# Expert phase: which engine copies the first-layer expert weights into the working tile, and the order of ScalarE's work per tile

A Trainium2 kernel in raw Bass, reviewed for correctness before it was run.

## The reference

~~~python
import numpy as np
import jax
import jax.numpy as jnp
def _softmax(x, axis=-1):
    return jax.nn.softmax(x, axis=axis)
def _gelu(x):
    return jax.nn.gelu(x, approximate=True)
def _silu(x):
    return jax.nn.silu(x)
def _sigmoid(x):
    return jax.nn.sigmoid(x)
def _layernorm(x, axis=-1, eps=1e-05):
    m = jnp.mean(x, axis=axis, keepdims=True)
    v = jnp.var(x, axis=axis, keepdims=True)
    return (x - m) / jnp.sqrt(v + eps)
def _scatter_add(tgt, idx, src, axis=0):
    return tgt.at[idx].add(src)
def _segment_sum(src, seg, n):
    return jax.ops.segment_sum(src, seg, n)
kernel_name = 'mk_flamingo_gated_d2_seqx_r4_bf2016'
def setup_inputs(seed: int=0):
    np.random.seed(seed)
    _w = jnp.asarray
    def _rec_inputs():
        import jax
        import jax.numpy as jnp
        _rk = jax.random.key(seed)
        x = -0.0002928 + 1 * jax.random.normal(jax.random.fold_in(_rk, 1), (16, 256, 256), jnp.float32)
        _lenS = 256 - jax.random.randint(jax.random.fold_in(_rk, 7), (16,), 0, max(1, 256 // 4) + 1, jnp.int32)
        _lenS2 = 77 - jax.random.randint(jax.random.fold_in(_rk, 8), (16,), 0, max(1, 77 // 4) + 1, jnp.int32)
        _ctx_1024P = jax.random.normal(jax.random.fold_in(_rk, 11), (16, 16, 256), jnp.float32)
        _ctx_1024c = jax.random.dirichlet(jax.random.fold_in(_rk, 511), 0.3 * jnp.ones((16,), jnp.float32), (16, 77))
        _ctx_1024t = jnp.einsum('bsk,bkd->bsd', _ctx_1024c, _ctx_1024P)
        _ctx_1024t = _ctx_1024t * jax.lax.rsqrt(jnp.mean(jnp.square(_ctx_1024t)) + 1e-12) * 0.953939
        ctx_1024 = -1.39393e-06 + 0.999914 * (_ctx_1024t + 0.3 * jax.random.normal(jax.random.fold_in(_rk, 611), (16, 77, 256), jnp.float32))
        _validS = jnp.arange(256)[None, :] < _lenS[:, None]
        _validS2 = jnp.arange(77)[None, :] < _lenS2[:, None]
        _causal = jnp.tril(jnp.ones((256, 256), dtype=bool))
        mask_BxSxS2_ff0 = jnp.where(jnp.ones((16, 256, 77), dtype=bool), 0.0, -1000000000.0).astype(jnp.float32)
        _g = jax.random.normal(jax.random.fold_in(_rk, 9001), (2, 2), jnp.float32)
        _g = jnp.sign(_g) * jnp.maximum(jnp.abs(_g), 1.0) + (_g == 0) * 1.0
        g_xattn = _g[0]
        g_ffn = _g[1]
        return (x, ctx_1024, mask_BxSxS2_ff0, g_xattn, g_ffn)
    x, ctx_1024, mask_BxSxS2_ff0, g_xattn, g_ffn = _rec_inputs()
    def _L0_xattn_setup():
        import jax, jax.numpy as jnp
        import numpy as np
        HEADS = 16
        MASK_VAL = 1000000000000.0
        key = jax.random.key(seed)
        ks = jax.random.split(key, 6)
        B, S, F = (2, 512, 256)
        scale = 1.0 / np.sqrt(F)
        return {'attend_from': jax.random.normal(ks[0], (B, S, F), jnp.float32), 'attend_to': jax.random.normal(ks[1], (B, S, F), jnp.float32), 'w_q': jax.random.normal(ks[2], (F, F), jnp.float32) * scale, 'b_q': jnp.zeros((F,), jnp.float32), 'w_kv': jax.random.normal(ks[3], (F, 2 * F), jnp.float32) * scale, 'b_kv': jnp.zeros((2 * F,), jnp.float32), 'w_out': jax.random.normal(ks[4], (F, F), jnp.float32) * scale, 'b_out': jnp.zeros((F,), jnp.float32)}
    _L0_xattn_all = _L0_xattn_setup()
    _L0_xattn_in = {k: v for k, v in _L0_xattn_all.items() if k in ('w_q', 'b_q', 'w_kv', 'b_kv', 'w_out', 'b_out')}
    del _L0_xattn_all
    def _L0_ffn_setup():
        import jax, jax.numpy as jnp
        import numpy as np
        E, H, I = (8, 256, 1024)
        B, S = (4, 512)
        key = jax.random.key(seed)
        k0, k1, k2, k3 = jax.random.split(key, 4)
        s = 0.02
        return {'hidden_states': jax.random.normal(k0, (B, S, H), dtype=jnp.float32), 'w1': jax.random.normal(k1, (E, H, I), dtype=jnp.float32) * s, 'b1': jnp.zeros((E, I), dtype=jnp.float32), 'w2': jax.random.normal(k2, (E, I, H), dtype=jnp.float32) * s, 'b2': jnp.zeros((E, H), dtype=jnp.float32), 'wr': jax.random.normal(k3, (H, E), dtype=jnp.float32) * s, 'br': jnp.zeros((E,), dtype=jnp.float32)}
    _L0_ffn_all = _L0_ffn_setup()
    _L0_ffn_in = {k: v for k, v in _L0_ffn_all.items() if k in ('w1', 'b1', 'w2', 'b2', 'wr', 'br')}
    del _L0_ffn_all
    def _L1_xattn_setup():
        import jax, jax.numpy as jnp
        import numpy as np
        B, S, D, H = (4, 512, 256, 8)
        DEPTH = D // H
        def _split_heads(x):
            b, s, _ = x.shape
            return x.reshape(b, s, H, DEPTH).transpose(0, 2, 1, 3)
        key = jax.random.key(seed)
        ks = jax.random.split(key, 8)
        sc = 1.0 / np.sqrt(D)
        return {'q': jax.random.normal(ks[0], (B, S, D), jnp.float32), 'k': jax.random.normal(ks[1], (B, S, D), jnp.float32), 'v': jax.random.normal(ks[2], (B, S, D), jnp.float32), 'mask': jnp.zeros((B, S, S), jnp.float32), 'wq_kernel': jax.random.normal(ks[3], (D, D), jnp.float32) * sc, 'wq_bias': jnp.zeros((D,), jnp.float32), 'wk_kernel': jax.random.normal(ks[4], (D, D), jnp.float32) * sc, 'wk_bias': jnp.zeros((D,), jnp.float32), 'wv_kernel': jax.random.normal(ks[5], (D, D), jnp.float32) * sc, 'wv_bias': jnp.zeros((D,), jnp.float32)}
    _L1_xattn_all = _L1_xattn_setup()
    _L1_xattn_in = {k: v for k, v in _L1_xattn_all.items() if k in ('wq_kernel', 'wq_bias', 'wk_kernel', 'wk_bias', 'wv_kernel', 'wv_bias')}
    del _L1_xattn_all
    def _L1_ffn_setup():
        import jax, jax.numpy as jnp
        import numpy as np
        H = 256
        I = 256
        E = 8
        key = jax.random.key(seed)
        ks = jax.random.split(key, 8)
        s = 0.02
        x = jax.random.normal(ks[0], (4, 512, H), dtype=jnp.float32)
        Wg = jax.random.normal(ks[1], (H, E), dtype=jnp.float32) * s
        bg = jnp.zeros((E,), dtype=jnp.float32)
        W1 = jax.random.normal(ks[2], (E, H, I), dtype=jnp.float32) * s
        b1 = jnp.zeros((E, I), dtype=jnp.float32)
        W2 = jax.random.normal(ks[3], (E, I, H), dtype=jnp.float32) * s
        b2 = jnp.zeros((E, H), dtype=jnp.float32)
        return {'x': x, 'Wg': Wg, 'bg': bg, 'W1': W1, 'b1': b1, 'W2': W2, 'b2': b2}
    _L1_ffn_all = _L1_ffn_setup()
    _L1_ffn_in = {k: v for k, v in _L1_ffn_all.items() if k in ('Wg', 'bg', 'W1', 'b1', 'W2', 'b2')}
    del _L1_ffn_all
    return {'x': x, 'ctx_1024': ctx_1024, 'mask_BxSxS2_ff0': mask_BxSxS2_ff0, 'g_xattn': g_xattn, 'g_ffn': g_ffn, 'L0_xattn_w_q': _L0_xattn_in['w_q'], 'L0_xattn_b_q': _L0_xattn_in['b_q'], 'L0_xattn_w_kv': _L0_xattn_in['w_kv'], 'L0_xattn_b_kv': _L0_xattn_in['b_kv'], 'L0_xattn_w_out': _L0_xattn_in['w_out'], 'L0_xattn_b_out': _L0_xattn_in['b_out'], 'L0_ffn_w1': _L0_ffn_in['w1'], 'L0_ffn_b1': _L0_ffn_in['b1'], 'L0_ffn_w2': _L0_ffn_in['w2'], 'L0_ffn_b2': _L0_ffn_in['b2'], 'L0_ffn_wr': _L0_ffn_in['wr'], 'L0_ffn_br': _L0_ffn_in['br'], 'L1_xattn_wq_kernel': _L1_xattn_in['wq_kernel'], 'L1_xattn_wq_bias': _L1_xattn_in['wq_bias'], 'L1_xattn_wk_kernel': _L1_xattn_in['wk_kernel'], 'L1_xattn_wk_bias': _L1_xattn_in['wk_bias'], 'L1_xattn_wv_kernel': _L1_xattn_in['wv_kernel'], 'L1_xattn_wv_bias': _L1_xattn_in['wv_bias'], 'L1_ffn_Wg': _L1_ffn_in['Wg'], 'L1_ffn_bg': _L1_ffn_in['bg'], 'L1_ffn_W1': _L1_ffn_in['W1'], 'L1_ffn_b1': _L1_ffn_in['b1'], 'L1_ffn_W2': _L1_ffn_in['W2'], 'L1_ffn_b2': _L1_ffn_in['b2']}
def reference(x, ctx_1024, mask_BxSxS2_ff0, g_xattn, g_ffn, L0_xattn_w_q, L0_xattn_b_q, L0_xattn_w_kv, L0_xattn_b_kv, L0_xattn_w_out, L0_xattn_b_out, L0_ffn_w1, L0_ffn_b1, L0_ffn_w2, L0_ffn_b2, L0_ffn_wr, L0_ffn_br, L1_xattn_wq_kernel, L1_xattn_wq_bias, L1_xattn_wk_kernel, L1_xattn_wk_bias, L1_xattn_wv_kernel, L1_xattn_wv_bias, L1_ffn_Wg, L1_ffn_bg, L1_ffn_W1, L1_ffn_b1, L1_ffn_W2, L1_ffn_b2):
    import jax
    import jax.numpy as jnp
    def _L0_xattn_ref(attend_from, attend_to, w_q, b_q, w_kv, b_kv, w_out, b_out):
        import jax, jax.numpy as jnp
        import numpy as np
        HEADS = 16
        MASK_VAL = 1000000000000.0
        B, S, F = attend_from.shape
        H = HEADS
        d = F // H
        Z = attend_to.shape[1]
        qry = (attend_from @ w_q + b_q).reshape(B, S, H, d)
        kv = attend_to @ w_kv + b_kv
        key, val = jnp.split(kv, 2, axis=-1)
        key = key.reshape(B, Z, H, d)
        val = val.reshape(B, Z, H, d)
        logits = jnp.einsum('bshd,bzhd->bhsz', qry, key)
        mask = jnp.triu(jnp.ones((S, Z), dtype=logits.dtype)) * MASK_VAL
        logits = logits - mask
        attn = jax.nn.softmax(logits, axis=-1)
        out = jnp.einsum('bhsz,bzhd->bshd', attn, val).reshape(B, S, F)
        return out @ w_out + b_out
    def _L0_ffn_ref(hidden_states, w1, b1, w2, b2, wr, br):
        import jax, jax.numpy as jnp
        import numpy as np
        E, H, I = (8, 256, 1024)
        B, S = (4, 512)
        b, s, h = hidden_states.shape
        x = hidden_states.reshape(-1, h)
        logits = x @ wr + br
        probs = jax.nn.softmax(logits, axis=-1)
        top_p, top_i = jax.lax.top_k(probs, 2)
        gate = top_p[:, 0] / (top_p[:, 0] + top_p[:, 1])
        top1 = top_i[:, 0]
        out = jnp.zeros_like(x)
        n_experts = w1.shape[0]
        for e in range(n_experts):
            hmid = jax.nn.gelu(x @ w1[e] + b1[e], approximate=False)
            hout = hmid @ w2[e] + b2[e]
            mask = top1 == e
            out = out + jnp.where(mask[:, None], hout * gate[:, None], 0.0)
        return out.reshape(b, s, h)
    def _L1_xattn_ref(q, k, v, mask, wq_kernel, wq_bias, wk_kernel, wk_bias, wv_kernel, wv_bias):
        import jax, jax.numpy as jnp
        import numpy as np
        B, S, D, H = (4, 512, 256, 8)
        DEPTH = D // H
        def _split_heads(x):
            b, s, _ = x.shape
            return x.reshape(b, s, H, DEPTH).transpose(0, 2, 1, 3)
        qp = q @ wq_kernel + wq_bias
        kp = k @ wk_kernel + wk_bias
        vp = v @ wv_kernel + wv_bias
        qh, kh, vh = (_split_heads(qp), _split_heads(kp), _split_heads(vp))
        scale = 1.0 / jnp.sqrt(jnp.asarray(DEPTH, qh.dtype))
        scores = jnp.einsum('bhsd,bhtd->bhst', qh, kh) * scale
        scores = scores + mask[:, None, :, :] * jnp.asarray(-1000000000.0, scores.dtype)
        attn = jax.nn.softmax(scores, axis=-1)
        out = jnp.einsum('bhst,bhtd->bhsd', attn, vh)
        return out.transpose(0, 2, 1, 3).reshape(q.shape[0], q.shape[1], D)
    def _L1_ffn_ref(x, Wg, bg, W1, b1, W2, b2):
        import jax, jax.numpy as jnp
        import numpy as np
        H = 256
        I = 256
        E = 8
        B, S, Hd = x.shape
        xf = x.reshape(-1, Hd)
        logits = xf @ Wg + bg
        gates = jax.nn.softmax(logits, axis=-1)
        idx = jnp.argmax(gates, axis=-1)
        h = jax.nn.gelu(jnp.einsum('th,ehi->tei', xf, W1) + b1, approximate=False)
        y = jnp.einsum('tei,eih->teh', h, W2) + b2
        out = jnp.take_along_axis(y, idx[:, None, None], axis=1)[:, 0, :]
        return out.reshape(B, S, Hd)
    x = x + jnp.tanh(g_xattn[0]) * _L0_xattn_ref(_layernorm(x, axis=-1), ctx_1024, L0_xattn_w_q, L0_xattn_b_q, L0_xattn_w_kv, L0_xattn_b_kv, L0_xattn_w_out, L0_xattn_b_out)
    x = x + jnp.tanh(g_ffn[0]) * _L0_ffn_ref(_layernorm(x, axis=-1), L0_ffn_w1, L0_ffn_b1, L0_ffn_w2, L0_ffn_b2, L0_ffn_wr, L0_ffn_br)
    x = x + jnp.tanh(g_xattn[1]) * _L1_xattn_ref(_layernorm(x, axis=-1), ctx_1024, ctx_1024, mask_BxSxS2_ff0, L1_xattn_wq_kernel, L1_xattn_wq_bias, L1_xattn_wk_kernel, L1_xattn_wk_bias, L1_xattn_wv_kernel, L1_xattn_wv_bias)
    x = x + jnp.tanh(g_ffn[1]) * _L1_ffn_ref(_layernorm(x, axis=-1), L1_ffn_Wg, L1_ffn_bg, L1_ffn_W1, L1_ffn_b1, L1_ffn_W2, L1_ffn_b2)
    return x
_drawn_inputs = setup_inputs
def setup_inputs(seed=0):
    import zlib
    import numpy as np
    out = dict(_drawn_inputs(seed))
    spreads = {'g_ffn': (-1.0, 0.6),
     'L0_xattn_b_q': (0.0, 0.1),
     'L0_xattn_b_kv': (0.0, 0.1),
     'L0_xattn_b_out': (0.0, 0.1),
     'L0_ffn_b1': (0.0, 0.516),
     'L0_ffn_b2': (0.0, 0.1),
     'L0_ffn_br': (0.0, 0.1),
     'L1_xattn_wq_bias': (0.0, 0.398),
     'L1_xattn_wk_bias': (0.0, 0.8),
     'L1_xattn_wv_bias': (0.0, 0.1),
     'L1_ffn_bg': (0.0, 0.1),
     'L1_ffn_b1': (0.0, 0.691),
     'L1_ffn_b2': (0.0, 0.1)}
    factors = {}
    for name, (base, spread) in spreads.items():
        noise = np.random.default_rng([zlib.crc32(name.encode()), seed]).standard_normal(out[name].shape)
        drawn = base * np.exp(spread * noise) if base else spread * noise
        out[name] = jnp.asarray(drawn.astype(out[name].dtype))
    for name, factor in factors.items():
        out[name] = (out[name] * factor).astype(out[name].dtype)
    return out
~~~

## The kernel before

This version passed the check below.

Parts that the change does not touch are left out, as marked.

~~~python
from contextlib import ExitStack
import concourse.bass as bass
from concourse import mybir
ALU = mybir.AluOpType
ACT = mybir.ActivationFunctionType
F32 = mybir.dt.float32
BF16 = mybir.dt.bfloat16
I32 = mybir.dt.int32
AX = mybir.AxisListType.X
P = 128
NB, S, D, Z = 16, 256, 256, 77
NC = D // P
TPB = S // P
NT = NB * TPB
E = 8
SLOT_TILES = (NB * S + E * (P - 1)) // P
REGION = NB * S + P
MIN_TILES = NB * S // P
NROWS = E * REGION + (SLOT_TILES - MIN_TILES) * P
EPS = 1e-5
RING = 6
ROW = D + 2
HG = 4
GZ = HG * Z
# ... lines 25 to 27 left out
ATT = {
# ... lines 29 to 31 left out
HIDDEN = {0: 1024, 1: 256}
H_RING = 3
# ... lines 34 to 63 left out
def flamingo_kernel(nc, x, ctx_in, mask, g_xattn, g_ffn,
                    w_q0, b_q0, w_kv0, b_kv0, w_o0, b_o0, w1_0, b1_0, w2_0, b2_0, wr0, br0,
                    w_q1, b_q1, w_k1, b_k1, w_v1, b_v1, wr1, br1, w1_1, b1_1, w2_1, b2_1, out):
    with ExitStack() as ctx:
        def sb(name, shape, dt=F32):
            return ctx.enter_context(nc.sbuf_tensor(name, shape, dt))
        def sem(name):
            return ctx.enter_context(nc.semaphore(name))
        slots_dram = nc.dram_tensor("slot_rows", (NROWS, ROW), F32, kind="Internal").ap()
        xmid_dram = nc.dram_tensor("x_between_layers", (NB * S, D), F32, kind="Internal").ap()
        xres = sb("xres", [P, NT, ROW])
        w1sb = sb("w1sb", [P, E * NC, 1024])
        w2sb = sb("w2sb", [P, E * 8, D])
        wq, wk, wv, wo = (sb(n, [P, NC, D]) for n in ("wq", "wk", "wv", "wo"))
# ... lines 78 to 86 left out
        slot_i = sb("slot_i", [P, NT], I32)
        tile_expert = sb("tile_expert", [1, 40], I32)
        tile_row = sb("tile_row", [1, 40], I32)
        pad_row = sb("pad_row", [1, E], I32)
# ... lines 91 to 98 left out
        SCRATCH = 7184
# ... lines 100 to 134 left out
        tile_no = sb("tile_no", [1, 40])
        (f_xn, f_xT, w1_tile, f_hT, f_st, f_mv, f_veps, f_rstd, *f_rows
         ) = carve([P, D], [P, NC, P], [P, NC, 1024], [P, 8, P], [P, 6], [P, 2], [P, 1], [P, 1], *[[P, ROW]] * RING, *[[P, D]] * RING)
        xs, f_y = f_rows[0:RING], f_rows[RING:]
        b1_rows = {0: w1sb[0:E, 14, :], 1: w1sb[0:E, 0, D:2 * D]}
        b2_rows = {0: w1sb[0:96, 15, 0:D], 1: w1sb[0:96, 0, 2 * D:3 * D]}
        ps = ctx.enter_context(nc.psum_tensor("ps", [P, 8, 512], F32))
        const_loaded = sem("const_loaded")
# ... lines 143 to 147 left out
        A = {}
# ... lines 149 to 156 left out
        R = {(n, L): sem(f"r{L}_{n}") for L in (0, 1) for n in (
# ... lines 158 to 160 left out
        F = {(n, L): sem(f"f{L}_{n}") for L in (0, 1) for n in (
            ["stats_done", "rstd_done", "x_done", "xT_ps", "xT_sb", "w1a_done", "w1b_done", "h_ps", "hT_sb",
             "y_ps", "y_sb"])}
        xs_loaded = [sem(f"xs_loaded{r}") for r in range(RING)]
# ... lines 165 to 170 left out
        def uses(r):
            return (SLOT_TILES - r + RING - 1) // RING
        def rows_back(eng, L):
            for r in range(RING):
                eng.wait_ge(y_scattered[r], 16 * uses(r) * (L + 1))
        consts_there, late_there = {0: 16 * 6, 1: 16 * 12}, {0: 16 * 6, 1: 16 * 8}
        def store_pads(eng, L, experts):
            for e in experts:
                r = eng.value_load(pad_row[0:1, e:e + 1], min_val=0, max_val=E * REGION - P)
                eng.dma_start(slots_dram[bass.ds(r, P), :], pad_rows[:]).then_inc(R["pads_stored", L], 16)
        block = ctx.enter_context(nc.Block())
        @block.sync
        def _(sp):
            def rows(w):
                return w.rearrange("(c p) n -> p c n", p=P)
            def cols(b):
                return b.rearrange("(c p) -> p c", p=P)
            def load_batch(L, b):
                wait(sp, A["x_loaded", L], 16 * b)
                src = x if L == 0 else xmid_dram.rearrange("(b s) d -> b s d", b=NB)
                sp.dma_start(xres[:, bass.ds(TPB * b, TPB), 0:D],
                             src[bass.ds(b, 1), :, :].rearrange("a (j p) d -> p (a j) d", p=P)).then_inc(A["x_loaded", L], 16)
                wait(sp, A["cT_ps", L], b)
                sp.dma_start(ctxs, ctx_in[bass.ds(b, 1), :, :].rearrange("a z d -> (a z) d")).then_inc(A["ctx_loaded", L], 16)
                if L == 1:
                    wait(sp, A["mask_done", L], b)
                    sp.dma_start(rawmask, mask[bass.ds(b, 1), :, :].rearrange("a (j p) z -> p (a j) z", p=P)
                                 ).then_inc(A["mask_loaded", L], 16)
            def load_consts(L):
                q, late = const_loaded, late_loaded
                wk_src, wv_src = (w_kv0[:, 0:D], w_kv0[:, D:2 * D]) if L == 0 else (w_k1, w_v1)
                sp.dma_start(wq[:], rows(w_q0 if L == 0 else w_q1)).then_inc(q, 16)
                sp.dma_start(bq[:], cols(b_q0 if L == 0 else b_q1), allow_slow_non_contiguous=True).then_inc(q, 16)
                sp.dma_start(wk[:], rows(wk_src)).then_inc(q, 16)
                sp.dma_start(wv[:], rows(wv_src)).then_inc(q, 16)
                sp.dma_start(bk[:], cols(b_kv0[0:D] if L == 0 else b_k1), allow_slow_non_contiguous=True).then_inc(q, 16)
                sp.dma_start(bv[:], (b_kv0[D:2 * D] if L == 0 else b_v1).partition_broadcast(Z)).then_inc(q, 16)
                if L == 0:
# ... lines 209 to 220 left out
            def load_weights(L, b):
                wait(sp, weights_loaded[L], 32 * b)
                if L == 0:
                    sp.dma_start(w1sb[:, bass.ds(b, 1), :],
                                 w1_0.rearrange("e (c p) n -> (e c) p n", p=P)[bass.ds(b, 1), :, :].rearrange("a p n -> p a n")
                                 ).then_inc(weights_loaded[L], 16)
                    sp.dma_start(w2sb[:, bass.ds(4 * b, 4), :],
                                 w2_0.rearrange("e (c p) n -> (e c) p n", p=P)[bass.ds(4 * b, 4), :, :].rearrange("a p n -> p a n")
                                 ).then_inc(weights_loaded[L], 16)
                else:
                    for dst, src in ((w1sb[:, :, 0:D], w1_1), (w2sb, w2_1)):
                        sp.dma_start(dst[:, bass.ds(b, 1), :],
                                     src.rearrange("e (c p) n -> (e c) p n", p=P)[bass.ds(b, 1), :, :].rearrange("a p n -> p a n")
                                     ).then_inc(weights_loaded[L], 16)
            def experts_io(L):
# ... lines 236 to 243 left out
                def row_of(i):
                    return bass.ds(sp.value_load(tile_row[0:1, bass.ds(i, 1)], min_val=0, max_val=NROWS - P), P)
                for i in range(RING - 1):
                    sp.dma_start(xs[i][:], slots_dram[row_of(i), :]).then_inc(xs_loaded[i], 16)
                if L == 0:
                    load_consts(1)
                def step(i, r, m):
                    if not isinstance(i, int) or i + RING - 1 < SLOT_TILES:
                        wait(sp, F["y_sb", L], i)
                        nxt = (r + RING - 1) % RING
                        sp.dma_start(xs[nxt][:], slots_dram[row_of(i + RING - 1), :]).then_inc(xs_loaded[nxt], 16)
                loop(sp, SLOT_TILES, step, unroll=RING)
            for L in (0, 1):
                if L == 0:
# ... lines 258 to 274 left out
        def _(pool):
# ... lines 276 to 318 left out
            for L in (0, 1):
                U = ATT[L]["units"]
# ... lines 321 to 324 left out
                def scatter(k):
                    pool.wait_ge(R["slot_done", L], k + 1)
                    for t in range(TPB * k, TPB * k + TPB):
                        pool.indirect_dma_start(slots_dram, bass.IndirectOffsetOnAxis(ap=slot_i[:, t:t + 1], axis=0),
                                                xres[:, t, :], None).then_inc(R["scattered", L], 16)
                def add_bias(b, j):
                    pool.wait_ge(A["res_done", 0], TPB * b + j + 1)
                    t = xres[:, bass.ds(TPB * b + j, 1), 0:D].rearrange("p a d -> p (a d)")
                    pool.tensor_tensor(t, t, gated_bo[:], ALU.add).then_inc(A["bo_done", 0], 1)
                def use_v(b):
# ... lines 335 to 374 left out
                def rstd_tile(i):
                    make_rstd(F["stats_done", L], f_rstd_chain, SLOT_TILES * L, F["rstd_done", L], i, f_mv[:, 1:2], f_veps, f_rstd, 1)
                def scatter_tile(i, r, m):
                    if before(i, SLOT_TILES - 4):
                        rstd_tile(i + 4)
                    pool.wait_ge(F["y_sb", L], i + 1)
                    pool.sem_inc(pool_wait_carried, 1)
                    dst = xmid_dram if L == 0 else out.rearrange("b s d -> (b s) d")
                    pool.indirect_dma_start(dst, bass.IndirectOffsetOnAxis(ap=token_i[:, r:r + 1], axis=0), f_y[r], None,
                                            bounds_check=NB * S - 1, oob_is_err=False).then_inc(y_scattered[r], 16)
                for i in range(4):
                    rstd_tile(i)
                loop(pool, SLOT_TILES, scatter_tile, unroll=RING)
        @block.scalar
        def _(act):
            for L in (0, 1):
                U = ATT[L]["units"]
                act.wait_ge(const_loaded, consts_there[L])
                if L == 1:
                    act.activation(bq[:], bq[:], ACT.Copy, scale=(D // ATT[1]["H"]) ** -0.5).then_inc(bq_done, 1)
                    act.wait_ge(bq_done, 1)
                def xT_evac(b):
                    act.wait_ge(A["xT_ps", L], b + 1)
                    wait(act, A["q_ps", L], b)
                    wait(act, R["lg_ps", L], b - 2 if L == 0 else b - 3)
                    act.activation(xT.rearrange("p a b -> p (a b)"), ps[:, 7, :], ACT.Copy).then_inc(A["xT_sb", L], 1)
                def cT_evac(b):
                    act.wait_ge(A["cT_ps", L], b + 1)
                    wait(act, A["kv_ps", L], b)
                    act.activation(cT.rearrange("p a b -> p (a b)"), ps[:, 7, 0:NC * Z], ACT.Copy).then_inc(A["cT_sb", L], 1)
                def q_evac(b):
                    act.wait_ge(A["q_ps", L], b + 1)
# ... lines 407 to 415 left out
                def pt_evac(b, u):
                    n = U * b + u
                    for g in range(2):
                        act.wait_ge(A["pt_ps", L], 2 * n + g + 1)
                        if g == 0:
                            wait(act, A["av_ps", L], n)
                        act.activation(pt_sb[g].rearrange("p a b -> p (a b)"), ps[0:Z, 4 + g, :], ACT.Copy
                                       ).then_inc(A["pt_sb", L], 1)
                def exp_gap(k):
                    act.wait_ge(R["gap_done", 0], k + 1)
                    act.activation(gate_new[:], gate_new[:], ACT.Exp).then_inc(R["gate_exp", 0], 1)
                def attnT_evac(b, j):
                    act.wait_ge(A["at_ps", L], TPB * b + j + 1)
                    wait(act, A["wo_ps", L], TPB * b + j)
                    act.activation(attnT.rearrange("p a b -> p (a b)"), ps[:, 7, 0:D], ACT.Copy).then_inc(A["at_sb", L], 1)
                def rT_evac(k):
                    act.wait_ge(R["xT_ps", L], k + 1)
                    wait(act, A["q_ps", L], upto(k + (3 if L == 0 else 4), NB))
                    wait(act, R["lg_ps", L], k)
                    act.activation(xT.rearrange("p a b -> p (a b)"), ps[:, 7, :], ACT.Copy).then_inc(R["xT_sb", L], 1)
                xT_evac(0)
                cT_evac(0)
                q_evac(0)
                if L == 0:
                    act.wait_ge(late_loaded, late_there[0])
                    act.activation(tg[:], tg[:], ACT.Tanh).then_inc(tanh_done, 1)
                    act.wait_ge(zeros_made, 1)
                    act.dma_start(slots_dram[E * REGION:NROWS, :].rearrange("(n p) d -> p n d", p=P),
                                  pad_rows[:].unsqueeze(1).broadcast_to([P, SLOT_TILES - MIN_TILES, ROW])).then_inc(zero_stored, 16)
                exp_unit(0, 0)
                if L == 1:
                    exp_unit(0, 1)
                    xT_evac(1)
                    cT_evac(1)
                    q_evac(1)
                def batch0(b, _r, _m):
                    nxt = before(b, NB - 1)
                    if since(b, 2):
                        rT_evac(b - 2)
                    pt_evac(b, 0)
                    if not isinstance(b, int) or b > 0:
                        attnT_evac(b - 1, 1)
                    exp_unit(b, 1)
                    exp_unit(b, 2)
                    pt_evac(b, 1)
                    if nxt:
                        xT_evac(b + 1)
                        cT_evac(b + 1)
                    exp_unit(b, 3)
                    if nxt:
                        q_evac(b + 1)
                    pt_evac(b, 2)
                    if since(b, 2):
                        exp_gap(b - 2)
                    attnT_evac(b, 0)
                    pt_evac(b, 3)
                    if nxt:
                        exp_unit(b + 1, 0)
                def batch1(b, _r, _m):
                    pt_evac(b, 0)
                    if since(b, 2):
                        rT_evac(b - 2)
                    if before(b, NB - 2):
                        xT_evac(b + 2)
                    if before(b, NB - 1):
                        exp_unit(b + 1, 0)
                    if before(b, NB - 2):
                        cT_evac(b + 2)
                    pt_evac(b, 1)
                    if before(b, NB - 2):
                        q_evac(b + 2)
                    if before(b, NB - 1):
                        exp_unit(b + 1, 1)
                if L == 0:
                    loop(act, NB, batch0, head=3)
                    rT_evac(NB - 2)
                    attnT_evac(NB - 1, 1)
                    rT_evac(NB - 1)
                    exp_gap(NB - 2)
                    exp_gap(NB - 1)
                else:
                    loop(act, NB, batch1, head=3, tail=2)
                    rT_evac(NB - 2)
                    rT_evac(NB - 1)
                act.wait_ge(R["pads_known", L], 1)
                act.wait_ge(zeros_made, 1)
                store_pads(act, L, range(1, E, 2))
                half = HIDDEN[L] // P // 2
                def expert_of(i):
                    return act.value_load(tile_expert[0:1, bass.ds(i, 1)], min_val=0, max_val=E - 1)
                def copy_w1(i):
                    e = expert_of(i)
                    wait(act, F["h_ps", L], 2 * (i - 1) + 2)
                    cols = slice(half * P, 2 * half * P)
                    act.activation(w1_tile[:, :, cols], w1sb[:, bass.ds(e * NC, NC), cols], ACT.Copy
                                   ).then_inc(F["w1b_done", L], 1)
                def xT_evac(i):
                    act.wait_ge(F["xT_ps", L], i + 1)
                    wait(act, F["h_ps", L], 2 * i)
                    act.activation(f_xT.rearrange("p a b -> p (a b)"), ps[:, 7, 0:D], ACT.Copy).then_inc(F["xT_sb", L], 1)
                def gelus(i, r):
                    e = expert_of(i)
                    wait(act, F["y_ps", L], i)
                    for h in range(2):
                        act.wait_ge(F["h_ps", L], 2 * i + h + 1)
                        for n in range(h * half, (h + 1) * half):
                            ins = act.activation(f_hT[:, n, :], ps[:, 2 * r + n // 4, (n % 4) * P:(n % 4 + 1) * P], ACT.Gelu,
                                                 bias=b1T[:, n, bass.ds(e, 1)])
                        ins.then_inc(F["hT_sb", L], 1)
                act.wait_ge(R["routed", L], 1)
                act.wait_ge(weights_loaded[L], 16 * 2 * NB)
                copy_w1(0)
                xT_evac(0)
                copy_w1(1)
                def tile(i, r, _m):
                    if before(i, SLOT_TILES - 1):
                        xT_evac(i + 1)
                    gelus(i, r)
                    if before(i, SLOT_TILES - 2):
                        copy_w1(i + 2)
                loop(act, SLOT_TILES, tile, unroll=H_RING)
        @block.tensor
        def _(pe):
            pe.wait_ge(const_made, 2)
            for L in (0, 1):
                U, H, hpc = (ATT[L][k] for k in ("units", "H", "hpc"))
                d = D // H
                def turn_x(b):
                    pe.wait_ge(A["xhat_done", L], b + 1)
                    wait(pe, A["v_evac", L], b)
                    if L == 0:
                        wait(pe, A["res_done", 0], TPB * (b - 1))
                    else:
                        wait(pe, R["xT_sb", L], b - 3)
                    for c in range(NC):
                        for j in range(TPB):
                            ins = pe.transpose(ps[:, 7, c * S + j * P:c * S + (j + 1) * P], xhat[:, j, c * P:(c + 1) * P], ident[:])
                    ins.then_inc(A["xT_ps", L], 1)
                def turn_ctx(b):
                    pe.wait_ge(A["ctx_loaded", L], 16 * b + 16)
                    pe.wait_ge(A["xT_sb", L], b + 1)
                    for c in range(NC):
                        ins = pe.transpose(ps[:, 7, c * Z:(c + 1) * Z], ctxs[:, c * P:(c + 1) * P], ident[0:Z, 0:Z])
                    ins.then_inc(A["cT_ps", L], 1)
                def project_q(b):
                    pe.wait_ge(A["cT_sb", L], b + 1)
                    if isinstance(b, int) and b == 0:
                        pe.wait_ge(const_loaded, consts_there[L])
                    for f in range(NC):
                        for k in range(NC):
                            ins = pe.matmul(ps[:, 7, f * S:(f + 1) * S], wq[:, k, f * P:(f + 1) * P], xT[:, k, :],
                                            start=(k == 0), stop=(k == NC - 1))
                    ins.then_inc(A["q_ps", L], 1)
                def project_kv(b):
                    pe.wait_ge(A["q_sb", L], b + 1)
                    for f in range(NC):
                        for k in range(NC):
                            pe.matmul(ps[:, 7, f * Z:(f + 1) * Z], wk[:, k, f * P:(f + 1) * P], cT[:, k, :],
                                      start=(k == 0), stop=(k == NC - 1))
                    for k in range(NC):
                        ins = pe.matmul(ps[0:Z, 7, D:2 * D], cT[:, k, :], wv[:, k, :], start=(k == 0), stop=(k == NC - 1))
                    ins.then_inc(A["kv_ps", L], 1)
                def scores(b, u):
                    n, buf = U * b + u, u % 2
                    if u == 0:
                        pe.wait_ge(A["kbd_done", L], b + 1)
                        pe.wait_ge(A["q_sb", L], b + 1)
                    wait(pe, A["sub_done", L], n - 1)
                    if L == 0 and u == 1:
                        wait(pe, R["lg_done", L], b - 2)
                    for g in range(2):
                        if L == 0:
                            lhs, rhs = qT[:, u % 2, (u // 2) * P:(u // 2 + 1) * P], kbd[:, u % 2, g * GZ:(g + 1) * GZ]
                        else:
                            lhs, rhs = qT[:, g, u * P:(u + 1) * P], kbd[:, g, 0:GZ]
                        ins = pe.matmul(ps[:, 2 * buf + g, 0:GZ], lhs, rhs, start=True, stop=True)
                    ins.then_inc(A["s_ps", L], 1)
                def turn_p(b, u):
                    n = U * b + u
                    pe.wait_ge(A["exp_done", L], n + 1)
                    for g in range(2):
                        wait(pe, A["pt_sb", L], 2 * n + g - 1)
                        for k in range(HG):
                            ins = pe.transpose(ps[0:Z, 4 + g, k * P:(k + 1) * P], p_sb[u % 2][:, g, k * Z:(k + 1) * Z], ident[:])
                        ins.then_inc(A["pt_ps", L], 1)
                def weigh_v(b, u):
                    n = U * b + u
                    j, first = (u // 2, u % 2 == 0) if L == 0 else (u, True)
                    if u == 0:
                        pe.wait_ge(A["v_done", L], b + 1)
                    if first:
                        wait(pe, A["attn_done", L], TPB * b + j)
                    for g in range(2):
                        pe.wait_ge(A["pt_sb", L], 2 * n + g + 1)
                        for k in range(HG):
                            h = (u % 2) * 8 + g * HG + k if L == 0 else g * HG + k
                            ins = pe.matmul(ps[:, 6, h * (d + 1):(h + 1) * (d + 1)], pt_sb[g][:, k, :],
                                            vaug[:, h * (d + 1):(h + 1) * (d + 1)], start=True, stop=True)
                    ins.then_inc(A["av_ps", L], 1)
                def turn_attn(b, j):
                    if j == 0 and before(b, NB - 1):
                        pe.wait_ge(A["v_evac", L], b + 2)
                    else:
                        wait(pe, A["res_done", L], TPB * b + j)
                    if j == 1:
# ... lines 621 to 745 left out
                KC = HIDDEN[L] // P
                half = KC // 2
                pe.wait_ge(weights_loaded[L], 16 * 2 * NB)
                pe.wait_ge(R["routed", L], 1)
# ... lines 750 to 757 left out
                def hidden(i, r):
                    pe.wait_ge(F["xT_sb", L], i + 1)
                    wait(pe, F["hT_sb", L], 2 * (i - H_RING) + 2)
                    for h in range(2):
                        pe.wait_ge(F["w1b_done" if h else "w1a_done", L], i + 1)
                        for n in range(h * half, (h + 1) * half):
                            for k in range(NC):
                                ins = pe.matmul(ps[:, 2 * r + n // 4, (n % 4) * P:(n % 4 + 1) * P], w1_tile[:, k, n * P:(n + 1) * P],
                                                f_xT[:, k, :], start=(k == 0), stop=(k == NC - 1))
                        ins.then_inc(F["h_ps", L], 1)
                def down(i):
                    e = pe.value_load(tile_expert[0:1, bass.ds(i, 1)], min_val=0, max_val=E - 1)
                    wait(pe, F["y_sb", L], i)
                    pe.matmul(ps[:, 6, 0:D], flat(expert_rows[:, bass.ds(e, 1), :]), b2w[:], start=True, stop=False)
                    for k in range(KC):
                        if k % half == 0:
                            pe.wait_ge(F["hT_sb", L], 2 * i + k // half + 1)
                        ins = pe.matmul(ps[:, 6, 0:D], f_hT[:, k, :], flat(w2sb[:, bass.ds(e * KC + k, 1), :]),
                                        start=False, stop=(k == KC - 1))
                    ins.then_inc(F["y_ps", L], 1)
# ... lines 778 to 780 left out
                def tile(i, r, _m):
                    if before(i, SLOT_TILES - 1):
                        hidden(i + 1, (r + 1) % H_RING)
                    if before(i, SLOT_TILES - 2):
                        f_turn(i + 2)
                    down(i)
                loop(pe, SLOT_TILES, tile, unroll=H_RING)
        @block.vector
        def _(dve):
# ... lines 790 to 803 left out
            for L in (0, 1):
# ... lines 805 to 810 left out
                def row(t):
                    return xres[:, bass.ds(t, 1), 0:D].rearrange("p a d -> p (a d)")
                def prep_stats(b):
                    prep.begin(b)
# ... lines 815 to 919 left out
                def choose(k):
# ... lines 921 to 947 left out
                    if L == 0 and old:
                        dve.tensor_scalar(xres[:, bass.ds(TPB * (k - 1), TPB), D], gate_new[:], tg[:, 2:3], None, ALU.mult)
                    if old:
                        dve.tensor_copy(slot_i[:, bass.ds(TPB * (k - 1), TPB)], slot_f).then_inc(R["slot_done", L], 1)
                    if not new:
                        return
# ... lines 954 to 984 left out
                split_bias(L)
                def batch0(b, _r, _m):
                    nxt, past = before(b, NB - 1), not isinstance(b, int) or b > 0
                    softmax_unit(b, 1)
                    softmax_unit(b, 2)
                    if nxt:
                        prep_apply(b + 1)
                    if past:
                        residual(b - 1, 1)
                    softmax_unit(b, 3)
                    normalise(b, 0)
                    if past:
                        row_stats(b - 1)
                    if since(b, 2):
                        choose(b - 2)
                    if nxt:
                        make_kbd(b + 1)
                        make_v(b + 1)
                        softmax_unit(b + 1, 0)
                    if before(b, NB - 2):
                        prep_stats(b + 2)
                    residual(b, 0)
                    if past:
                        row_apply(b - 1)
                    normalise(b, 1)
                def batch1(b, _r, _m):
                    if before(b, NB - 2):
                        prep_apply(b + 2)
                    if before(b, NB - 1):
                        softmax_unit(b + 1, 0)
                    if since(b, 1):
                        row_stats(b - 1)
                    normalise(b, 0)
                    if before(b, NB - 1):
                        softmax_unit(b + 1, 1)
                    if since(b, 1):
                        row_apply(b - 1)
                    if before(b, NB - 2):
                        scale_mask(b + 2)
                    if before(b, NB - 3):
                        prep_stats(b + 3)
                    if before(b, NB - 2):
                        make_kbd(b + 2)
                        make_v(b + 2)
                    normalise(b, 1)
                    if since(b, 2):
                        choose(b - 2)
                if L == 0:
                    dve.wait_ge(tanh_done, 1)
                    prep_stats(1)
                    loop(dve, NB, batch0, unroll=2, head=2)
                    residual(NB - 1, 1)
                else:
                    loop(dve, NB, batch1, unroll=2, head=2, tail=2)
                row_stats(NB - 1)
                row_apply(NB - 1)
                choose(NB - 2)
                choose(NB - 1)
                choose(NB)
                dve.wait_ge(R["lg_done", L], NB + 1)
                dve.wait_ge(R["slot_done", L], NB)
                link = ch.link
                dve.tensor_copy(pad_row[:], row_base[0:1]).then_inc(R["pads_known", L], 1)
                dve.memset(ones8, 1.0)
                link(dve.tensor_tensor(total, row_base[:], region0[:], ALU.subtract))
                link(dve.tensor_tensor(steps_below, total.unsqueeze(2).broadcast_to([P, E, NT]),
                                       steps128[:].unsqueeze(1).broadcast_to([P, E, NT]), ALU.is_gt))
                link(dve.tensor_reduce(tiles, steps_below, AX, ALU.add))
                link(dve.tensor_tensor_scan(tend, ones8, tiles, 0.0, ALU.mult, ALU.add))
                dve.tensor_scalar(delta, tiles, -float(P), float(REGION), ALU.mult, ALU.add)
                link(dve.tensor_tensor(te_cmp, tile_no[:].unsqueeze(2).broadcast_to([1, 40, E]),
                                       tend[0:1].unsqueeze(1).broadcast_to([1, 40, E]), ALU.is_ge))
                dve.tensor_reduce(te_sum, te_cmp, AX, ALU.add)
                link(dve.scalar_tensor_tensor(out=delta[:, E - 1:E], in0=tend[:, E - 1:E], scalar=float(P),
                                              in1=delta[:, E - 1:E], op0=ALU.mult, op1=ALU.add))
                dve.tensor_scalar(tile_expert[:], te_sum, float(E - 1), None, ALU.min)
                link(dve.tensor_scalar(delta[:, E - 1:E], delta[:, E - 1:E], -float(MIN_TILES * P), None, ALU.add))
                link(dve.tensor_tensor(te_cmp, te_cmp, delta[0:1].unsqueeze(1).broadcast_to([1, 40, E]), ALU.mult))
                link(dve.tensor_reduce(te_sum, te_cmp, AX, ALU.add))
                link(dve.scalar_tensor_tensor(out=tile_row[:], in0=tile_no[:], scalar=float(P), in1=te_sum, op0=ALU.mult,
                                              op1=ALU.add))
                dve.tensor_copy(row_base[:], region0[:]).then_inc(R["routed", L], 1)
                half = HIDDEN[L] // P // 2
                fch = Chain(dve, experts_link, wait_carried)
                def copy_w1(i):
                    e = dve.value_load(tile_expert[0:1, bass.ds(i, 1)], min_val=0, max_val=E - 1)
                    wait(dve, F["h_ps", L], 2 * (i - 1) + 1)
                    dve.tensor_copy(w1_tile[:, :, 0:half * P], w1sb[:, bass.ds(e * NC, NC), 0:half * P]
                                    ).then_inc(F["w1a_done", L], 1)
                def f_stats(i, r, m):
                    fch.begin(i + SLOT_TILES * L)
                    wait(dve, F["x_done", L], i)
                    dve.wait_ge(xs_loaded[r], 16 * (m + 1 + uses(r) * L))
                    dve.sem_inc(wait_carried, 1)
                    fch.link(dve.bn_stats(f_st, xs[r][:, 0:D]))
                    dve.bn_aggr(f_mv, f_st).then_inc(F["stats_done", L], 1)
                def f_apply(i, r):
                    dve.wait_ge(F["rstd_done", L], i + 1)
                    wait(dve, F["xT_ps", L], i)
                    dve.tensor_scalar(f_xn, xs[r][:, 0:D], f_mv[:, 0:1], f_rstd, ALU.subtract, ALU.mult).then_inc(F["x_done", L], 1)
                def finish(i, r, m):
                    wait(dve, y_scattered[r], 16 * (m + uses(r) * L))
                    dve.tensor_copy(token_i[:, r:r + 1], xs[r][:, D + 1:ROW])
                    dve.wait_ge(F["y_ps", L], i + 1)
                    dve.scalar_tensor_tensor(out=f_y[r], in0=ps[:, 6, 0:D], scalar=xs[r][:, D:D + 1] if L == 0 else tg[:, 3:4],
                                             in1=xs[r][:, 0:D], op0=ALU.mult, op1=ALU.add).then_inc(F["y_sb", L], 1)
                dve.wait_ge(R["routed", L], 1)
                dve.wait_ge(weights_loaded[L], 16 * 2 * NB)
                copy_w1(0)
                for i in range(3):
                    f_stats(i, i, 0)
                    if i == 2:
                        copy_w1(1)
                    f_apply(i, i)
                f_stats(3, 3, 0)
                def tile(i, r, m):
                    if before(i, SLOT_TILES - 3):
                        f_apply(i + 3, (r + 3) % RING)
                    if before(i, SLOT_TILES - 4):
                        f_stats(i + 4, (r + 4) % RING, m + (r + 4) // RING)
                    if before(i, SLOT_TILES - 2):
                        copy_w1(i + 2)
                    finish(i, r, m)
                loop(dve, SLOT_TILES, tile, unroll=RING)
_INS = ['x', 'ctx_1024', 'mask_BxSxS2_ff0', 'g_xattn', 'g_ffn', 'L0_xattn_w_q', 'L0_xattn_b_q', 'L0_xattn_w_kv',
        'L0_xattn_b_kv', 'L0_xattn_w_out', 'L0_xattn_b_out', 'L0_ffn_w1', 'L0_ffn_b1', 'L0_ffn_w2', 'L0_ffn_b2',
        'L0_ffn_wr', 'L0_ffn_br', 'L1_xattn_wq_kernel', 'L1_xattn_wq_bias', 'L1_xattn_wk_kernel', 'L1_xattn_wk_bias',
        'L1_xattn_wv_kernel', 'L1_xattn_wv_bias', 'L1_ffn_Wg', 'L1_ffn_bg', 'L1_ffn_W1', 'L1_ffn_b1', 'L1_ffn_W2',
        'L1_ffn_b2']
def kernel(**inputs):
    import numpy as _np
    import concourse.bacc as _bacc
    from concourse import mybir as _mybir
    from concourse.bass_utils import run_bass_kernel_spmd as _run
    nc = _bacc.Bacc("TRN2", target_bir_lowering=False, num_devices=1)
    arrays, args = {}, []
    for name in _INS:
        a = _np.ascontiguousarray(inputs[name])
        arrays[f"in_{name}_dram"] = a
        args.append(nc.dram_tensor(f"in_{name}_dram", a.shape, _mybir.dt.from_np(a.dtype), kind="ExternalInput").ap())
    args.append(nc.dram_tensor("out_0_dram", (NB, S, D), _mybir.dt.float32, kind="ExternalOutput").ap())
    flamingo_kernel(nc, *args)
    r = _run(nc, [arrays], core_ids=[0])
    return r.results[0]["out_0_dram"]
~~~

## The change

In layer 1 the hidden width is only 256, so ScalarE now copies both halves of each tile's first expert matrix, which takes that copy off VectorE. In layer 0 VectorE keeps the first half and ScalarE the second. ScalarE's loop is also reordered: the GELUs of tile i come first, then the evacuation of the transposed rows for tile i+2 and the weight copies for tile i+2. The next hidden matmul therefore finds its inputs ready earlier.

~~~diff
--- before.py
+++ after.py
@@ -502,14 +502,18 @@
                 store_pads(act, L, range(1, E, 2))
                 half = HIDDEN[L] // P // 2
                 def expert_of(i):
                     return act.value_load(tile_expert[0:1, bass.ds(i, 1)], min_val=0, max_val=E - 1)
-                def copy_w1(i):
+                def copy_w1(i, h, e):
+                    wait(act, F["h_ps", L], 2 * (i - 1) + h + 1)
+                    cols = slice(h * half * P, (h + 1) * half * P)
+                    act.activation(w1_tile[:, :, cols], w1sb[:, bass.ds(e * NC, NC), cols], ACT.Copy
+                                   ).then_inc(F["w1b_done" if h else "w1a_done", L], 1)
+                def copies(i):
                     e = expert_of(i)
-                    wait(act, F["h_ps", L], 2 * (i - 1) + 2)
-                    cols = slice(half * P, 2 * half * P)
-                    act.activation(w1_tile[:, :, cols], w1sb[:, bass.ds(e * NC, NC), cols], ACT.Copy
-                                   ).then_inc(F["w1b_done", L], 1)
+                    if L == 1:
+                        copy_w1(i, 0, e)
+                    copy_w1(i, 1, e)
                 def xT_evac(i):
                     act.wait_ge(F["xT_ps", L], i + 1)
                     wait(act, F["h_ps", L], 2 * i)
                     act.activation(f_xT.rearrange("p a b -> p (a b)"), ps[:, 7, 0:D], ACT.Copy).then_inc(F["xT_sb", L], 1)
@@ -523,17 +527,17 @@
                                                  bias=b1T[:, n, bass.ds(e, 1)])
                         ins.then_inc(F["hT_sb", L], 1)
                 act.wait_ge(R["routed", L], 1)
                 act.wait_ge(weights_loaded[L], 16 * 2 * NB)
-                copy_w1(0)
+                copies(0)
                 xT_evac(0)
-                copy_w1(1)
+                xT_evac(1)
+                copies(1)
                 def tile(i, r, _m):
-                    if before(i, SLOT_TILES - 1):
-                        xT_evac(i + 1)
                     gelus(i, r)
                     if before(i, SLOT_TILES - 2):
-                        copy_w1(i + 2)
+                        xT_evac(i + 2)
+                        copies(i + 2)
                 loop(act, SLOT_TILES, tile, unroll=H_RING)
         @block.tensor
         def _(pe):
             pe.wait_ge(const_made, 2)
@@ -1066,12 +1070,13 @@
                 dve.tensor_copy(row_base[:], region0[:]).then_inc(R["routed", L], 1)
                 half = HIDDEN[L] // P // 2
                 fch = Chain(dve, experts_link, wait_carried)
                 def copy_w1(i):
-                    e = dve.value_load(tile_expert[0:1, bass.ds(i, 1)], min_val=0, max_val=E - 1)
-                    wait(dve, F["h_ps", L], 2 * (i - 1) + 1)
-                    dve.tensor_copy(w1_tile[:, :, 0:half * P], w1sb[:, bass.ds(e * NC, NC), 0:half * P]
-                                    ).then_inc(F["w1a_done", L], 1)
+                    if L == 0:
+                        e = dve.value_load(tile_expert[0:1, bass.ds(i, 1)], min_val=0, max_val=E - 1)
+                        wait(dve, F["h_ps", L], 2 * (i - 1) + 1)
+                        dve.tensor_copy(w1_tile[:, :, 0:half * P], w1sb[:, bass.ds(e * NC, NC), 0:half * P]
+                                        ).then_inc(F["w1a_done", L], 1)
                 def f_stats(i, r, m):
                     fch.begin(i + SLOT_TILES * L)
                     wait(dve, F["x_done", L], i)
                     dve.wait_ge(xs_loaded[r], 16 * (m + 1 + uses(r) * L))
~~~

## The check

The check is the build for the chip, then a run in the instruction-level simulator with its race detector on. The run must end, and the outputs must be finite and agree with the reference within bounds. The ways it can end:

A. it passes
B. a data race: two accesses to the same memory (SBUF, PSUM or DRAM) that nothing orders, a PSUM bank conflict among them
C. a semaphore race: a wait that different increments can meet, or an increment or clear that is not ordered with a wait and can change what the wait sees
D. deadlock or hang: instructions wait on each other for ever, whether the build finds the cycle, the simulator stops, or the run times out
E. NaN or inf turns up in an output or on the way
F. wrong values: finite, but they differ from the reference by more than the check allows
G. a read of memory that was never written or still holds another tile's data, or an access out of bounds
H. the build refuses the kernel: no space, an operand or instruction that the hardware rules do not allow, or a check of the builder such as low-precision accumulation
I. the chip stops the program with an error

## The review, before the run

**Deadlock from the new ScalarE order (highest risk).** ScalarE now runs `copies(0)`, `xT_evac(0)`, `xT_evac(1)`, `copies(1)`, then per tile `gelus(i)`, `xT_evac(i+2)`, `copies(i+2)`.
- `xT_evac(1)` waits `xT_ps` ≥ 2 and `h_ps` ≥ 2. Hidden(0) needs only `xT_sb` ≥ 1 and both w1 counters ≥ 1. These come from `copies(0)`, from `xT_evac(0)` and, in layer 0, from VectorE's opening `copy_w1(0)`.
- TensorE's loop starts with `hidden(i + 1)` and `f_turn(i + 2)`, so the three omitted lines before it must issue both turns 0 and 1 and hidden(0).
- In the loop, `xT_evac(i+2)` waits for `f_turn(i+2)`, which TensorE issues after `hidden(i+1)` and before `down(i)`. Hidden(i+1) needs `xT_sb` ≥ i+2 and the w1 counters ≥ i+2, all produced in ScalarE's trip i−1 or VectorE's trip i−1.
- `f_turn(i+2)` needs `x_done` ≥ i+3, from `f_apply(i+2)` in VectorE's trip i−1. That waits only on turn i+1 and on rstd.
- `down(i)` needs `gelus(i)`, which now comes first in the trip. `gelus(i)` needs `y_ps` ≥ i, from `down(i-1)`. No cycle closes.

**Counts.** SLOT_TILES is 5112 // 128 = 39. Evacuations are 0, 1 and 2..38, so 39. Copies are also 39 per half. In layer 1 `w1a_done` gets 39 increments, all from ScalarE; in layer 0 it gets 39, all from VectorE. The guard `before(i, SLOT_TILES - 2)` already stood in this loop, so the peeled tail covers it.

**w1_tile reuse.** Half h is overwritten after `wait(act, F["h_ps", L], 2 * (i - 1) + h + 1)`. Hidden(i−1) increments `h_ps` to 2(i−1)+h+1 right after the last matmul that reads that half. For i = 0 the values are −1 and 0, so no wait is needed.

**w1_tile over attention scratch (least trusted place).** In layer 1 ScalarE, not VectorE, first writes columns 0:128 of a carved region that attention also used. The omitted `carve` lines hide what lies there. VectorE's old write came after nothing but `R["routed"]` and `weights_loaded`, plus its own earlier program. ScalarE waits on both of these, and `routed` is incremented by VectorE's last routing instruction. ScalarE therefore inherits every ordering VectorE had. The layer 0 writer is covered too: ScalarE's last GELU waits on hidden(38), which waited on `w1a_done`.

**PSUM banks.** In layer 1 `half` is 1, so both hidden halves share bank 2r. A GELU that read half 0 while TensorE wrote half 1 would collide.
- `gelus(i)` follows `xT_evac(i+1)` from the previous trip, or from the prologue for i = 0. That evacuation waits `h_ps` ≥ 2i+2, so both halves are finished.
- For i = 38 there is no such evacuation. `y_ps` ≥ 38 covers it, because hidden(38) precedes down(37) on TensorE. This was the same before the change.
- Bank 7 is rewritten by `f_turn(i+2)` only after hidden(i+1) has waited `xT_sb` ≥ i+2.

**f_xT.** There is a single buffer. `xT_evac(i)` waits `h_ps` ≥ 2i, so hidden(i−1) has read it.

**VectorE without its `h_ps` wait in layer 1.** Nothing else leaned on that wait. `f_xn` is guarded by `xT_ps`, `f_mv` by `x_done`, bank 6 by `y_ps`, and `f_y` and `token_i` by `y_scattered[r]`.

**Shapes and numerics.** Both sides of the copy are [128, 2, 128] fp32 in layer 1 and [128, 2, 512] in layer 0. `cols` covers 0:256 of `w1sb` in layer 1, exactly what `load_weights` fills. A `Copy` activation already moved half the matrix, so values stay within bounds. `e` is loaded once and used for both copies.

Chances: A 93%, B 2.5%, C 0.5%, D 2%, E 0.3%, F 0.7%, G 0.4%, H 0.5%, I 0.1%.

Forecast: A

## The result

The version passed the check.

## Which parts matter

Each of these was run through the same check:

- the change without its part at lines 1070 to 1073 (from `e = dve.value_load(tile_expert[0:1, bass.ds(i, 1)], min_val=0, max_val`) of the kernel before: failed with a data race ("RaceCondition: Single-core race (core 0) / WRITE(scratch) without proper synchronization with prior op WRITE(scratch) which is Activation instruction #898, but this WRITE is only synchronized with Activation instructions through #893. / Prior Instruction I-3794 : ACT Activation out=[dt.float32@scratch_set+512:[[7184, 128], [1024, 2], [1, 128]]] in=[dt.float32@w1sb_set:R[Activation_tmp_3792][[16384, 128], [1024, 2], [1, 128]], 0, 1, 0] func=ActivationFunctionType.Copy  update:S[f1_w1a_done]++1")

## Why

**One writer per half of `w1_tile`.** The part run decides this place. In layer 1 ScalarE now writes both halves, through `if L == 1:` and `copy_w1(i, 0, e)`, and VectorE's body is wrapped in `if L == 0:`. In layer 0 VectorE alone writes the first half. With VectorE's copy left active in both layers, the run failed with a data race: "WRITE(scratch) without proper synchronization with prior op WRITE(scratch)".

The prior instruction starts at `scratch_set+512` and covers 2 by 128 elements. `carve` places `f_xn` (256 elements) and `f_xT` (256) before `w1_tile`, so 512 is its start and the 128 columns are layer 1's first half. The instruction's update is `f1_w1a_done`. The part of the message printed here does not show the engine of the later write; from the code it is VectorE's `tensor_copy` to the same columns.

Both copies of a tile would wait for the same `h_ps` value, 2(i−1)+1. That orders each of them after the matmuls that read the previous tile's half, but not against each other. Both would load the same expert, so equal bytes would not have excused the missing order. `w1a_done` would also rise twice per tile, 78 instead of 39, so TensorE's wait for i+1 would no longer prove that tile i is there. The race is what was reported; the effect of the count was not seen.

**Reuse of `w1_tile`.** `wait(act, F["h_ps", L], 2 * (i - 1) + h + 1)` lets half h be overwritten only after hidden(i−1) has read it. TensorE increments `h_ps` after the last matmul of each half. In ScalarE's new order `xT_evac(i)` stands before `copies(i)` and has already waited for `h_ps` ≥ 2i, so for i ≥ 1 it covers the wait of both halves as well.

**Order of ScalarE's waits.** TensorE's trip i is `hidden(i + 1)`, `f_turn(i + 2)`, `down(i)`. Hidden(i+1) needs `xT_sb` ≥ i+2, which ScalarE now supplies one trip earlier, so the prologue must hold `xT_evac(1)`. Suppose it were left out. ScalarE, past `gelus(0)`, would wait in `xT_evac(2)` for `xT_ps` ≥ 3. TensorE issues that turn only after hidden(1), where it would wait for `xT_sb` ≥ 2 with one evacuation made. Each would wait for the other (not run).

`gelus(i)` comes first in the trip, so `down(i)` gets its `hT_sb` before ScalarE waits for turn i+2, which TensorE issues before `down(i)`. Evacuations number 0, 1 and 2 to 38, which is SLOT_TILES = 39, and copies the same.

**PSUM bank shared by two halves.** In layer 1 `half` is 1, so both halves of tile i lie in bank 2r. A GELU on half 0 must not run while TensorE writes half 1. For i ≥ 1 the wait `y_ps` ≥ i suffices, since `down(i-1)` follows `hidden(i)` on TensorE. For i = 0 that wait is empty, and `xT_evac(1)` in the prologue, with its wait `h_ps` ≥ 2, covers it.

**Not settled.** The ScalarE reorder was not run without the rest, so no run shows which of its parts are needed or whether it saves time. Lines 778 to 780, with TensorE's first turns, are left out; the pass is the evidence for them.

## On a chip

The pass gives no time, so whether layer 1 gains from moving the copy to ScalarE is open; nothing shown measures it. The order on the two halves' shared PSUM bank must hold on the chip too: the Trainium skill's page "PSUM — Partial Sum Buffer" says that two engines on one bank and quadrant at once raise an error and can give wrong data, and here the code's `y_ps` and `h_ps` waits keep them apart.

## The review in hindsight

The forecast A was right. The deciding step was the count "In layer 1 `w1a_done` gets 39 increments, all from ScalarE; in layer 0 it gets 39, all from VectorE." It rests on the paired guards, and the run without VectorE's guard failed exactly there, in the first half of `w1_tile` in layer 1.

The review did not say what that guard prevents. It named the reuse of attention scratch as least trusted, and closed it with `routed`. The failing run shows that the closer risk in the same buffer was a second writer of the same tile, which no wait separates from the first.

One argument was narrower than the code. "For i = 38 there is no such evacuation. `y_ps` ≥ 38 covers it" treats this as a special case, but the `y_ps` wait covers every tile from 1 on. Tile 0 is covered by the prologue, where `xT_evac(1)` and then the second copy of `copies(1)` wait for `h_ps` ≥ 2. The conclusion is unaffected.

## What to carry to other kernels

When a copy moves to another engine under a condition, check that the old engine's copy is switched off under exactly the same condition. The failing run here had two writers of one buffer that both waited for the readers and never for each other. Count the copy's completion semaphore per layer and per engine: where the reader waits for i+1, one increment per tile. Two unordered writes of equal bytes are still a data race.
